# A change to a kernel

A Trainium2 kernel in Tile. Each change is traced through the code before it is run; then its result is given, and at the end why.

## The inputs

From the reference program:

~~~python
kernel_name = 'mk_prb_d2_jaxref_r4_7aa8d6'
~~~

The reference program's inputs, by name, type and shape:

~~~text
L0_attn_x: float32 [2, 2048, 256]
L0_attn_w_qkv: float32 [256, 768]
L0_attn_w_out: float32 [256, 256]
L0_ffn_w1: float32 [1024, 256]
L0_ffn_b1: float32 [1024]
L0_ffn_w2: float32 [256, 1024]
L0_ffn_b2: float32 [256]
L1_attn_time_mix_k: float32 [256]
L1_attn_time_mix_v: float32 [256]
L1_attn_time_mix_r: float32 [256]
L1_attn_W_k: float32 [256, 256]
L1_attn_W_v: float32 [256, 256]
L1_attn_W_r: float32 [256, 256]
L1_attn_W_o: float32 [256, 256]
L1_attn_time_decay: float32 [256]
L1_attn_time_first: float32 [256]
L1_ffn_router: float32 [256, 8]
L1_ffn_experts_gate: float32 [8, 256, 128]
L1_ffn_experts_up: float32 [8, 256, 128]
L1_ffn_experts_down: float32 [8, 128, 256]
L1_ffn_shared_gate: float32 [256, 256]
L1_ffn_shared_up: float32 [256, 256]
L1_ffn_shared_down: float32 [256, 256]
~~~

## The kernel

This version passes the check below. Parts that the changes do not touch are left out, as marked.

~~~python
from collections import deque
from contextlib import ExitStack
import numpy as np
import concourse.bass as bass
import concourse.tile as tile
from concourse import bass_isa, mybir
from concourse._compat import with_exitstack
from concourse.masks import make_identity
F32 = mybir.dt.float32
F32R = mybir.dt.float32r
F16 = mybir.dt.float16
I32 = mybir.dt.int32
U32 = mybir.dt.uint32
AF = mybir.ActivationFunctionType
ALU = mybir.AluOpType
AX = mybir.AxisListType
PSUM = bass.MemoryType.PSUM
DRAM = bass.MemoryType.DRAM
B, T, C = 2, 2048, 256
NH, HD = 16, 16
HID = 1024
NE = 8
ED = 128
P = 128
CH = 512
NT = CH // P
NCHUNK = B * T // CH
CT = 256
N2 = CT // P
CPB = T // CH
VW = NH * 17 + 15
EPS = 1e-5
NEG = -3.0e38
BOUND = 31.0
LAG = 2
PACE = 560.0
GROUPS = [(0, 4), (4, 7), (7, 8)]
PEQ = mybir.EngineType.PE
SPQ = mybir.EngineType.SP
INPUTS = [
# ... lines 41 to 46 left out
class Layer:
    def __init__(self, tc, io, out, ctx):
        self.tc, self.nc, self.io, self.out, self.ctx = tc, tc.nc, io, out, ctx
        self.V, self.S, self.G, self.PE = tc.nc.vector, tc.nc.scalar, tc.nc.gpsimd, tc.nc.tensor
        pool = lambda n, b, **k: ctx.enter_context(tc.tile_pool(name=n, bufs=b, **k))
        self.cp = pool("const", 1)
        self.sm = pool("small", 2)
        self.psS = pool("psS", 2, space=PSUM)
        self.psPV = pool("psPV", 1, space=PSUM)
        self.psM = pool("psM", 3, space=PSUM)
        self.dr = pool("dr", 1, space=DRAM)
    def mtile(self, name, dt=F32):
        n = CH if dt == F32 else 2 * CH
        return self.psM.tile([P, n], dt, tag="m", name=name)
    def const(self, name, shape, dt=F32):
        return self.cp.tile(shape, dt, tag=name, name=name)
    def setup(self):
        V, G, c, dr = self.V, self.G, self.const, self.dr
        self.id32 = c("id32", [P, P])
# ... lines 66 to 69 left out
        G.iota(self.iota, pattern=[[1, NE]], base=0, channel_multiplier=0, allow_small_or_imprecise_dtypes=True)
        self.iot = c("iot", [P, 40])
        G.iota(self.iot, pattern=[[1, 40]], base=0, channel_multiplier=0, allow_small_or_imprecise_dtypes=True)
# ... lines 73 to 77 left out
        self.xd = [dr.tile([CH, 2 * C], F16, name=f"xd{k}") for k in range(NCHUNK)]
        self.rd = [dr.tile([CH, C], F32, name=f"rd{k}") for k in range(NCHUNK)]
        self.x1d = [dr.tile([CH, C], F32, name=f"x1d{k}") for k in range(NCHUNK)]
        self.x2d = [dr.tile([CH, C], F32, name=f"x2d{k}") for k in range(NCHUNK)]
        self.cap = [CH * (b - a) for a, b in GROUPS]
        self.ntl = [-(-((2 * n + NE * (P - 1)) // P) // 2) * 2 for n in self.cap]
        self.xsd = [dr.tile([NE * (n + P), 2 * C], F16, name=f"xsd{k}") for k, n in enumerate(self.cap)]
        self.yd = [dr.tile([n * P, C], F32, name=f"yd{k}") for k, n in enumerate(self.ntl)]
    def col(self):
        self.nsc += 1
        return self.sc[:, self.nsc - 1 : self.nsc]
    def amax(self, i, src):
        V = self.V
        t = self.sm.tile([P, 1], F32, tag="am1", name="am1")
        V.tensor_reduce(t, src, AX.XY if len(src.shape) == 3 else AX.X, ALU.max, apply_absolute_value=True)
        V.tensor_tensor(self.am[:, i : i + 1], self.am[:, i : i + 1], t, ALU.max)
    def allmax(self, a, b):
        self.G.partition_all_reduce(self.amr[:, a:b], self.am[:, a:b], P, bass_isa.ReduceOp.absmax)
    def pow2(self, src):
        V = self.V
        e, r = self.col(), self.col()
        V.tensor_scalar(e, src, 1e-30, None, ALU.max)
        V.tensor_single_scalar(e.bitcast(I32), e.bitcast(I32), 0x7F800000, ALU.bitwise_and)
        V.reciprocal(r, e)
        return e, r
    def mulc(self, k, *xs):
        o = self.col()
        if len(xs) == 1:
            self.V.tensor_scalar(o, xs[0], k, None, ALU.mult)
        else:
            self.V.tensor_scalar(o, xs[0], xs[1], k, ALU.mult, ALU.mult)
            for x in xs[2:]:
                self.V.tensor_tensor(o, o, x, ALU.mult)
        return o
    def split(self, hi, lo, src, s, eng=None):
        if eng is self.S:
            self.S.activation(hi, src, AF.Copy, scale=s)
        elif eng is self.G:
            self.G.tensor_scalar(hi, src, s, 1.0, ALU.mult, ALU.mult)
        else:
            self.V.tensor_scalar(hi, src, s, None, ALU.mult)
        self.V.scalar_tensor_tensor(lo, src, s, hi, ALU.mult, ALU.subtract)
    def weights_a(self, st, p0):
        nc, V, S, G, PE, io, c = self.nc, self.V, self.S, self.G, self.PE, self.io, self.const
        w1 = st.tile([P, 8, C], F32, name="w1")
        nc.sync.dma_start(w1, io["L0_ffn_w1"].rearrange("(u p) d -> p u d", p=P))
        w2 = st.tile([P, 2, HID], F32, name="w2")
# ... lines 125 to 127 left out
        self.b2 = p0.tile([P, C], F32, name="b2")
        nc.sync.dma_start(self.b2, io["L0_ffn_b2"].partition_broadcast(P))
        wq = st.tile([P, 2, 3 * C], F32, name="wq")
        nc.sync.dma_start(wq, io["L0_attn_w_qkv"].rearrange("(u p) d -> p u d", p=P))
        id16 = st.tile([P, P], F16, name="id16")
        V.tensor_copy(id16, self.id32)
        s1 = st.tile([P, 8, C], F16, name="s1")
        S.activation(s1, w1, AF.Sign)
        s2 = st.tile([P, 2, HID], F16, name="s2")
        S.activation(s2, w2, AF.Sign)
        self.s1T = p0.tile([P, 2, HID], F16, name="s1T")
        self.s2T = p0.tile([P, 8, C], F16, name="s2T")
        for cc in range(2):
# ... lines 141 to 145 left out
        V.tensor_reduce(self.al1, w1, AX.X, ALU.add, apply_absolute_value=True)
        V.tensor_scalar(self.al1, self.al1, 1.0 / C, None, ALU.mult)
        al2 = c("al2", [P, 2])
        V.tensor_reduce(al2, w2, AX.X, ALU.add, apply_absolute_value=True)
# ... lines 150 to 162 left out
        self.sh = self.mulc(2.0**14, rh)
        V.tensor_scalar(al2, al2, self.mulc(2.0**-14 / HID, eh), None, ALU.mult)
        al2d = self.dr.tile([2, P], F32, name="al2d")
        nc.sync.dma_start(al2d.rearrange("u p -> p u"), al2)
        self.al2b = p0.tile([P, C], F32, name="al2b")
        nc.sync.dma_start(self.al2b, al2d.rearrange("u p -> (u p)").partition_broadcast(P))
        self.e0, self.r0 = self.pow2(self.amr[:, 2:3])
# ... lines 170 to 175 left out
    def weights_b(self, st):
        nc, V, S, G, PE, io, c = self.nc, self.V, self.S, self.G, self.PE, self.io, self.const
        wo = st.tile([P, 2, C], F32, name="wo")
# ... lines 179 to 186 left out
        W = {}
        for n in "kvro":
            W[n] = st.tile([P, 2, C], F32, name=f"W{n}")
# ... lines 190 to 192 left out
        gu = st.tile([P, NE + 2, 2, 2 * ED], F32, name="gu")
# ... lines 194 to 200 left out
        dn = st.tile([P, NE + 2, C], F32, name="dn")
# ... lines 202 to 206 left out
        om = self.sm.tile([P, 6], F32, tag="om", name="om")
# ... lines 208 to 222 left out
        self.ou = self.mulc(2.0**-17, self.e0, e1)
# ... lines 224 to 233 left out
        self.gts = self.mulc(2.0**-12, e3)
        e4, r4 = self.pow2(m(8))
        ws4 = self.mulc(2.0**11, r4)
        self.fu = self.mulc(2.0**-8, e3, e3, e4)
# ... lines 238 to 255 left out
        self.gu = c("guw", [P, NE + 2, 2, 2, 2 * ED], F16)
        self.dn = c("dnw", [P, NE + 2, 2, C], F16)
# ... lines 258 to 261 left out
    def layernorm(self, x, xn, name):
        V, G, wk = self.V, self.G, self.sm
        n = x.shape[1]
        st = wk.tile([P, n, 6], F32, tag="lnst", name=f"st{name}")
        mv = wk.tile([P, n, 2], F32, tag="lnmv", name=f"mv{name}")
        rs = wk.tile([P, n], F32, tag="lnrs", name=f"rs{name}")
# ... lines 268 to 272 left out
        for t in range(n):
            V.tensor_scalar(xn[:, t], x[:, t], mv[:, t, 0:1], rs[:, t : t + 1], ALU.subtract, ALU.mult)
    def halves(self, xhl, xn):
        self.S.copy(xhl[:, :, 0:C], xn)
        self.V.tensor_tensor(xhl[:, :, C:], xn, xhl[:, :, 0:C], ALU.subtract)
    def mm3(self, out, lh, ll, rh, rl, start, stop, **k):
        n = len(lh)
        seq = [(lh[i], rh[i]) for i in range(n)] + [(ll[i], rh[i]) for i in range(n)] + [(lh[i], rl[i]) for i in range(n)]
        for i, (a, b) in enumerate(seq):
            self.PE.matmul(out, a, b, start=start and i == 0, stop=stop and i == len(seq) - 1, **k)
    def prepare(self, c, xp):
        nc, V, G = self.nc, self.V, self.G
        x = xp.tile([P, NT, C], F32, tag="x", name=f"x{c}", bufs=3)
        nc.sync.dma_start(x, self.io["L0_attn_x"].flatten_outer_dims()[c * CH : (c + 1) * CH].rearrange("(t p) d -> p t d", p=P))
        xn = xp.tile([P, NT, C], F32, tag="xn", name=f"xn{c}", bufs=1)
        self.layernorm(x, xn, f"a{c}")
        xhl = xp.tile([P, NT, 2 * C], F16, tag="xhl", name=f"xhl{c}")
        self.halves(xhl, xn)
        xT = xp.tile([P, 4, CH], F16, tag="xT", name=f"xT{c}")
# ... lines 292 to 296 left out
        self.s0[c] = (x, xT, xp.tile([P, 8, 2, CH], F16, tag="h", name=f"h{c}"))
    def ffn_in(self, c, u, xp):
        S, PE = self.S, self.PE
        _, xT, h = self.s0[c]
        if u % 2 == 0:
            self.psh = self.psS.tile([P, 2, CH], F32, tag="s", name=f"psh{c}_{u}")
        ps = self.psh[:, u % 2]
        for k in range(4):
            PE.matmul(ps, self.s1T[:, k % 2, u * P : (u + 1) * P], xT[:, k], start=k == 0, stop=k == 3)
        hf = xp.tile([P, CH], F32, tag="hf", name=f"hf{c}_{u}", bufs=3)
        S.activation(hf, ps, AF.Gelu, bias=self.b1[:, u : u + 1], scale=self.al1[:, u : u + 1])
        self.split(h[:, u, 0], h[:, u, 1], hf, self.sh, self.G)
    def ffn_out(self, c, t, xp):
        V, G, PE = self.V, self.G, self.PE
        x, _, h = self.s0[c]
        ps = self.mtile(f"psr{c}_{t}")[:, 0:C]
        for u in range(8):
            for hl in range(2):
                PE.matmul(ps, h[:, u, hl, t * P : (t + 1) * P], self.s2T[:, u], start=u == 0 and hl == 0, stop=u == 7 and hl == 1)
        r = xp.tile([P, C], F32, tag="r", name=f"r{c}_{t}")
        V.tensor_tensor(r, ps, self.al2b, ALU.mult)
        G.tensor_tensor(r, r, x[:, t], ALU.add)
        self.nc.sync.dma_start(self.rd[c][t * P : (t + 1) * P], r)
    def stageA(self, c):
        nc, V, S, G, PE, wk = self.nc, self.V, self.S, self.G, self.PE, self.wk
        i = c % CPB
        ex = self.exact
        SD = F32 if ex else F16
        npk = 1 if ex else 2
        kTs, vs = [], []
        qT = [wk.tile([P, npk, CH], SD, tag="qT", name=f"qT{c}_{g}", bufs=6) for g in range(4)]
        xTs = {}
        def load(t):
            xTs[t] = wk.tile([P, 4, P], F16, tag="xTa", name=f"xTa{c}_{t}", bufs=2)
            nc.sync.dma_start_transpose(xTs[t], self.xd[c][t * P : (t + 1) * P])
        load(0)
        yield 0
        for t in range(NT):
# ... lines 335 to 338 left out
            kT = self.kv.tile([P, 4 * npk, P], SD, tag="kT", name=f"kT{nm}")
            v = self.kv.tile([P, VW], F32, tag="v", name=f"v{nm}")
# ... lines 341 to 352 left out
            ra = wk.tile([P, CH], F32, tag="ra", name=f"ra{nm}", bufs=1)
            rb = wk.tile([P, CH], F32, tag="rb", name=f"rb{nm}", bufs=1)
# ... lines 355 to 359 left out
            rot = wk.tile([P, CH], F32, tag="rot", name=f"rot{nm}", bufs=2)
# ... lines 361 to 366 left out
            else:
                S.activation(ra, rot, AF.Square)
                n2 = self.sm.tile([P, 2 * NH], F32, tag="n2", name=f"n2{nm}")
                V.tensor_reduce(n2, ra.rearrange("p (h e) -> p h e", e=16), AX.X, ALU.add)
                kr = self.sm.tile([P, NH], F32, tag="kr", name=f"kr{nm}")
# ... lines 372 to 384 left out
                bd = self.sm.tile([P, NH], F32, tag="bd", name=f"bd{nm}")
# ... lines 386 to 393 left out
        self.kTs[c], self.vs[c], self.qTs[c] = kTs, vs, qT
    def exact_rows(self, c, t, rq, rk, qT, kT, kTs):
        V, S, PE, wk = self.V, self.S, self.PE, self.wk
        nm = f"{c}_{t}"
# ... lines 398 to 401 left out
        V.tensor_copy(ks[:, :, 0:16], rk)
        def turn(src, dsts, w):
            ps = self.mtile(f"psx{nm}_{w}")
            for g in range(4):
                PE.transpose(ps[:, g * P : (g + 1) * P], src[:, 4 * g : 4 * g + 4, :].rearrange("p a b -> p (a b)"), self.id32)
            for g, dst in enumerate(dsts):
                V.tensor_copy(dst, ps[:, g * P : (g + 1) * P])
# ... lines 409 to 412 left out
        m = self.sm.tile([P, NH, CPB + 1], F32, tag="xm", name=f"xm{nm}")
        V.memset(m, NEG)
        for h in range(NH):
# ... lines 416 to 425 left out
            ra = wk.tile([P, P], F32, tag="ra", name=f"xd{nm}_{h}", bufs=1)
# ... lines 427 to 429 left out
        V.tensor_scalar(qs[:, :, 16:17], qs[:, :, 16:17], -1.0, None, ALU.mult)
        turn(qs, q, 2)
    def scores(self, c, g, j, a):
        V, S, G, PE, wk = self.V, self.S, self.G, self.PE, self.wk
        i, c0 = c % CPB, c - c % CPB
        qT, kT = self.qTs[c], self.kTs[c0 + j // NT][j % NT]
        q0 = max(0, j - i * NT) * P
        pr = 2 * g + a
        s = self.psS.tile([P, 2, CH], F32, tag="s", name=f"s{c}_{g}_{j}_{a}")
        for b in range(2):
            r, n, m = (slice(64 * a + 32 * b, 64 * a + 32 * b + 32), g, 0) if self.exact else (slice(64 * b, 64 * b + 64), pr, a)
            PE.matmul(s[:, b, q0:], kT[r, n, :], qT[g][r, m, q0:], start=True, stop=True)
        if self.exact and j >= i * NT:
            sd = s[:, :, q0 : q0 + P]
            V.tensor_tensor(sd, sd, self.maskT.unsqueeze(1).to_broadcast([P, 2, P]), ALU.add)
        p = wk.tile([P, 2, CH], F32, tag="p", name=f"p{c}_{g}_{j}_{a}", bufs=3)
        S.activation(p[:, :, q0:], s[:, :, q0:], AF.Exp)
        if j >= i * NT:
            pd = p[:, :, q0 : q0 + P]
            G.affine_select(pd, pd, pattern=[[0, 2], [1, P]], compare_op=ALU.is_ge, fill=0.0, base=0, channel_multiplier=-1)
        return p
    def weigh(self, c, g, j, a, p):
        V, PE, wk = self.V, self.PE, self.wk
        i, c0 = c % CPB, c - c % CPB
        nk = (i + 1) * NT
        v = self.vs[c0 + j // NT][j % NT]
        q0 = max(0, j - i * NT) * P
        if j == 0 and a == 0:
            self.pv = self.psPV.tile([P, CH], F32, tag="pv", name=f"pv{c}_{g}")
            if g == 0:
                self.o = wk.tile([P, NT, C], F32, tag="o", name=f"o{c}", bufs=1)
        pv, o = self.pv, self.o
        for b in range(2):
            h, r = 4 * g + 2 * a + b, 64 * a + 32 * b
            PE.matmul(pv[r : r + 32, q0:], v[:, 17 * h : 17 * h + 32], p[:, b, q0:], start=j == 0, stop=j == nk - 1, skip_group_check=True)
        if j < nk - 1 or a == 0:
            return
        oT = wk.tile([P, CH], F32, tag="oT", name=f"oT{c}_{g}", bufs=1)
        V.tensor_copy(oT, pv)
        ps = self.mtile(f"pso{c}_{g}")
        for t in range(NT):
            PE.transpose(ps[:, t * P : (t + 1) * P], oT[:, t * P : (t + 1) * P], self.id32)
        p4 = ps.rearrange("p (t h e) -> p t h e", t=NT, e=32)
        rc = self.sm.tile([P, NT, 4], F32, tag="rc", name=f"rc{c}_{g}")
        V.tensor_scalar(rc, p4[:, :, :, 16], 1e-30, None, ALU.max)
        V.reciprocal(rc, rc)
        for t in range(NT):
            V.tensor_tensor(
                o[:, t, 64 * g : 64 * g + 64].rearrange("p (h e) -> p h e", e=16), p4[:, t, :, 0:16],
                rc[:, t].unsqueeze(2).to_broadcast([P, 4, 16]), ALU.mult,
            )
    def stageC(self, c, o):
        nc, V, S, PE, wk = self.nc, self.V, self.S, self.PE, self.wk
        for t in range(NT):
            r = wk.tile([P, C], F32, tag="r0", name=f"r0{c}_{t}", bufs=2)
            nc.sync.dma_start(r, self.rd[c][t * P : (t + 1) * P])
            oT = wk.tile([P, 2, 2 * P], F16, tag="oTs", name=f"oTs{c}_{t}", bufs=1)
            ps = self.mtile(f"psoc{c}_{t}")
            for cc in range(2):
                PE.transpose(ps[:, cc * P : (cc + 1) * P], o[:, t, cc * P : (cc + 1) * P], self.id32)
            self.split(oT[:, 0], oT[:, 1], ps[:, 0:C], self.so, S)
            yield 250
            ps = self.mtile(f"psx1{c}_{t}")[:, 0:C]
            f = lambda hl: [oT[:, hl, cc * P : (cc + 1) * P] for cc in range(2)]
            w = lambda hl: [self.wo[:, hl, cc] for cc in range(2)]
            self.mm3(ps, f(0), f(1), w(0), w(1), True, True)
            V.scalar_tensor_tensor(r, ps, self.ou, r, ALU.mult, ALU.add)
            nc.sync.dma_start(self.x1d[c][t * P : (t + 1) * P], r)
            yield 650
    def stageD(self, c, hf):
        nc, V, S, G, PE, wk = self.nc, self.V, self.S, self.G, self.PE, self.wk
        first = c % CPB == 0 and hf == 0
        nm = f"{c}_{hf}"
        grp = next(k for k, (a, b) in enumerate(GROUPS) if a <= c < b)
        cap, SR = self.cap[grp], self.cap[grp] + P
        n0 = (c - GROUPS[grp][0]) * NT + hf * N2
        t2 = lambda tag, shape=(P, 2, CT), dt=F32, bufs=1: wk.tile(list(shape), dt, tag=tag, name=f"{tag}{nm}", bufs=bufs)
        small = lambda n, sh, dt=F32: self.sm.tile(sh, dt, tag=n, name=f"{n}{nm}")
        rows = slice(hf * CT, (hf + 1) * CT)
        x1 = t2("x1", (P, N2, C))
        nc.sync.dma_start(x1, self.x1d[c][rows].rearrange("(t p) d -> p t d", p=P))
        if n0 == 0:
            V.memset(self.cnt, 0.0)
        if first:
            V.memset(self.carry, 0.0)
            V.memset(self.carry[:, 0, :], NEG)
        yield 0
        xn = t2("xn2", (P, N2, C))
        self.layernorm(x1, xn, f"b{nm}")
        xhl = t2("xhl2", (P, N2, 2 * C), F16)
        self.halves(xhl, xn)
        xT = t2("xT2", (P, 4, CT), F16)
# ... lines 522 to 535 left out
        mx, pb, sm = small("rmx", [P, N2]), small("rpb", [P, N2, NE]), small("rsm", [P, N2])
# ... lines 537 to 544 left out
        m8, i8 = small("rm8", [P, N2, 8]), small("ri8", [P, N2, 8], U32)
        for t in range(N2):
            V.max(m8[:, t], pb[:, t])
            V.max_index(i8[:, t], m8[:, t], pb[:, t])
        tl = slice(n0, n0 + N2)
        ei, cf, rk = self.ei[:, tl], self.cf[:, tl], self.rk[:, tl]
        V.tensor_copy(ei, i8[:, :, 0:2])
        V.tensor_scalar(ei, ei, 7.0, None, ALU.min)
        V.tensor_copy(cf, m8[:, :, 0:2])
        oh = small("roh", [P, N2 * 2, NE])
        ef = ei.rearrange("p t k -> p (t k)").unsqueeze(2).to_broadcast([P, N2 * 2, NE])
        V.tensor_tensor(oh, self.iota.unsqueeze(1).to_broadcast([P, N2 * 2, NE]), ef, ALU.is_equal)
        oa = small("roa", [P, N2, NE], F16)
        o4 = oh.rearrange("p (t k) e -> p t k e", k=2)
        V.tensor_tensor(oa, o4[:, :, 0], o4[:, :, 1], ALU.add)
        yield 0
        ps = self.mtile(f"psrk{nm}")
        for m, mat in enumerate((self.below, self.ones)):
            PE.matmul(ps[:, m * N2 * NE : (m + 1) * N2 * NE], mat, oa.rearrange("p t e -> p (t e)"), start=True, stop=True)
        rr = small("rrr", [P, N2, NE])
        for t in range(N2):
            V.tensor_tensor(rr[:, t], ps[:, t * NE : (t + 1) * NE], self.cnt, ALU.add)
            V.tensor_tensor(self.cnt, self.cnt, ps[:, (N2 + t) * NE : (N2 + t + 1) * NE], ALU.add)
        for t in range(N2):
            V.tensor_tensor(o4[:, t], o4[:, t], rr[:, t].unsqueeze(1).to_broadcast([P, 2, NE]), ALU.mult)
        V.tensor_reduce(rk.rearrange("p t k -> p (t k)"), oh, AX.X, ALU.add)
        V.tensor_scalar(rk, rk, float(cap - 1), None, ALU.min)
        po = small("rpo", [P, N2 * 2], I32)
        V.scalar_tensor_tensor(po, ei.rearrange("p t k -> p (t k)"), float(SR), rk.rearrange("p t k -> p (t k)"), ALU.mult, ALU.add)
        for t in range(N2):
            for k in range(2):
                G.indirect_dma_start(self.xsd[grp], bass.IndirectOffsetOnAxis(ap=po[:, 2 * t + k : 2 * t + k + 1], axis=0), xhl[:, t], None)
# ... lines 577 to 582 left out
        for m, (n, dst) in enumerate((("k", kS), ("v", vS), ("r", eR))):
            ms = wk.tile([P, 2, 2, CT], F16, tag="ms", name=f"ms{nm}{n}", bufs=2)
            mf = wk.tile([P, 2, CT], F32, tag="so", name=f"mf{nm}{n}", bufs=1)
# ... lines 586 to 606 left out
        po = Pt[:, :, 0:CT]
# ... lines 608 to 617 left out
        S.activation(sn, sn, AF.Exp, scale=-1.0)
# ... lines 619 to 625 left out
        S.activation(d1, d1, AF.Exp, scale=-1.0)
# ... lines 627 to 649 left out
        th = t2("kS")
        S.activation(f(th), pg[0], AF.Tanh, scale=self.gts)
# ... lines 652 to 654 left out
        hT = t2("ms", (P, 2, 2, CT), F16, 2)
# ... lines 656 to 658 left out
        for t in range(N2):
            tok = slice(t * P, (t + 1) * P)
            a = acc[:, t * C : (t + 1) * C]
            self.mm3(a, [hT[:, 0, u, tok] for u in range(2)], [hT[:, 1, u, tok] for u in range(2)], [self.dn[:, NE + u, 0] for u in range(2)], [self.dn[:, NE + u, 1] for u in range(2)], t == 0, False, skip_group_check=True)
            self.mm3(a, [yh[:, u, tok] for u in range(2)], [yl[:, u, tok] for u in range(2)], [self.wyo[:, 0, u] for u in range(2)], [self.wyo[:, 1, u] for u in range(2)], False, True, skip_group_check=True)
        V.scalar_tensor_tensor(f(xn), acc, self.fu, f(x1), ALU.mult, ALU.add)
        nc.sync.dma_start(self.x2d[c][rows].rearrange("(t p) d -> p t d", p=P), xn)
        yield 2600
    def stageE(self, grp):
        nc, V, S, G, PE, wk = self.nc, self.V, self.S, self.G, self.PE, self.wk
        cap, SR, ntl = self.cap[grp], self.cap[grp] + P, self.ntl[grp]
        nt = cap // P
        one = lambda n, sh, dt=F32: self.cp.tile(sh, dt, tag=n, name=f"{n}{grp}{self.exact}")
# ... lines 672 to 687 left out
        of, oi = one("eof", [P, 40]), one("eoi", [P, 40], I32)
# ... lines 689 to 700 left out
        _, at = nc.values_load_multi_w_load_instructions(ti[0:1, 0:NE], engines=[SPQ], min_val=0, max_val=NE * SR - P)
# ... lines 702 to 705 left out
        ei = self.ei[:, 0:nt].rearrange("p t k -> p (t k)")
# ... lines 707 to 711 left out
        cf = one(f"ecf{grp}", [P, nt * 2])
        V.tensor_copy(cf, self.cf[:, 0:nt].rearrange("p t k -> p (t k)"))
        yield 0
        xs = {}
        def load(i):
            if i % 8 == 0:
                n = min(8, ntl - i)
                _, self.off = nc.values_load_multi_w_load_instructions(oi[0:1, i : i + n], engines=[SPQ], min_val=0, max_val=NE * SR - P)
            xs[i] = wk.tile([P, 4, P], F16, tag="xe", name=f"xe{grp}_{i}", bufs=4)
            nc.sync.dma_start_transpose(xs[i], self.xsd[grp][bass.ds(self.off[i % 8], P), :])
# ... lines 722 to 724 left out
        hs = None
        for i in range(0, ntl + 2, 2):
            if i < ntl:
# ... lines 728 to 733 left out
                ps = self.mtile(f"pse{grp}_{i}")
                p4 = ps.rearrange("p (t k n) -> p t k n", t=2, k=2)
                ids = [self.eid[(i + t) % 8] for t in range(2)]
                for t in range(2):
                    x = xs.pop(i + t)
                    for k in range(2):
                        w = lambda hl: [self.gu[:, bass.ds(ids[t], 1), hl, cc, k * ED : (k + 1) * ED].rearrange("p a b -> p (a b)") for cc in range(2)]
                        self.mm3(p4[:, t, k], w(0), w(1), [x[:, cc] for cc in range(2)], [x[:, 2 + cc] for cc in range(2)], True, True)
                th = wk.tile([P, 2, P], F32, tag="eth", name=f"eth{grp}_{i}", bufs=2)
                S.activation(th, p4[:, :, 0], AF.Tanh, scale=self.gts)
                V.scalar_tensor_tensor(th, th, 1.0, p4[:, :, 0], ALU.add, ALU.mult)
                V.tensor_tensor(th, th, p4[:, :, 1], ALU.mult)
                hT = wk.tile([P, 2, 2 * P], F16, tag="ehT", name=f"ehT{grp}_{i}", bufs=2)
                self.split(hT[:, 0], hT[:, 1], th.rearrange("p a b -> p (a b)"), 2.0**-26, S)
                yield 1400
            if hs is not None:
                j, hp, idp = hs
                ps = self.mtile(f"psy{grp}_{j}")
                for t in range(2):
                    tok = slice(t * P, (t + 1) * P)
                    w = lambda hl: self.dn[:, bass.ds(idp[t], 1), hl].rearrange("p a b -> p (a b)")
                    self.mm3(ps[:, t * C : (t + 1) * C], [hp[:, 0, tok]], [hp[:, 1, tok]], [w(0)], [w(1)], True, True)
                ys = wk.tile([P, 2, C], F32, tag="ys", name=f"ys{grp}_{j}", bufs=2)
                S.activation(ys.rearrange("p a b -> p (a b)"), ps, AF.Copy, scale=self.fu)
                nc.sync.dma_start(self.yd[grp][j * P : (j + 2) * P].rearrange("(t p) d -> p t d", p=P), ys)
                yield 650
            hs = (i, hT, ids)
        for n in range(nt):
            c, r = GROUPS[grp][0] + n // NT, (n % NT) * P
            x2 = wk.tile([P, C], F32, tag="x2", name=f"x2{grp}_{n}", bufs=2)
            nc.sync.dma_start(x2, self.x2d[c][r : r + P])
            ys = []
            for k in range(2):
                y = wk.tile([P, C], F32, tag=f"yg{k}", name=f"yg{k}{grp}_{n}", bufs=1)
# ... lines 768 to 774 left out
    def run(self):
        tc, nc, V, G = self.tc, self.nc, self.V, self.G
        self.setup()
        self.s0 = {}
        with tc.tile_pool(name="p0", bufs=1) as p0, tc.tile_pool(name="xp", bufs=2) as xp:
            with tc.tile_pool(name="wsta", bufs=1) as st:
                self.weights_a(st, p0)
                self.prepare(0, xp)
            with tc.tile_pool(name="wstb", bufs=1) as st:
# ... lines 784 to 799 left out
        self.cnt = c("cnt", [P, NE])
# ... lines 801 to 804 left out
        self.ones = c("ones", [P, P], F16)
        V.memset(self.ones, 1.0)
        self.below = c("below", [P, P], F16)
        G.affine_select(self.below, self.ones, pattern=[[1, P]], compare_op=ALU.is_ge, fill=0.0, base=-1, channel_multiplier=-1)
        nt = max(self.cap) // P
        self.ei, self.cf, self.rk = c("ei", [P, nt, 2]), c("cf", [P, nt, 2]), c("rk", [P, nt, 2])
# ... lines 811 to 815 left out
        self.wk = self.ctx.enter_context(tc.tile_pool(name="work", bufs=1))
        self.kv = self.ctx.enter_context(tc.tile_pool(name="kv", bufs=T // P))
        self.body(False)
        bm = self.sm.tile([P, NH], F32, name="bm")
        G.partition_all_reduce(bm, self.bmax, P, bass_isa.ReduceOp.max)
        flag = self.sm.tile([P, 1], F32, name="flag")
        V.tensor_reduce(flag, bm, AX.X, ALU.max)
        V.tensor_single_scalar(flag, flag, 8 * BOUND, ALU.is_le)
        fi = self.sm.tile([P, 1], I32, name="fi")
# ... lines 825 to 837 left out
    def body(self, exact):
        self.exact = exact
        self.kTs, self.vs, self.qTs = {}, {}, {}
        for _ in self.stageA(0):
            pass
        rest, side = deque(), deque()
        nxt = None
        def step():
# ... lines 846 to 853 left out
            if r is None:
                q.popleft()
                return 0
            return r
        def weigh(c, g, j, a, p):
            self.weigh(c, g, j, a, p)
            if g == 3 and a == 1 and j == (c % CPB + 1) * NT - 1:
                rest.append(self.stageC(c, self.o))
                rest.extend(self.stageD(c, h) for h in range(2))
                for k, (_, b) in enumerate(GROUPS):
                    if b == c + 1:
                        rest.append(k)
        self.turn = 0
        late, credit = [], 0.0
        for c in range(NCHUNK):
            nk = (c % CPB + 1) * NT
            units = [(g, j, a) for g in range(4) for j in range(nk) for a in range(2)]
            last = (c + 1) % CPB == 0
            first = len(units) - 2 * nk + 12 if last else 2
            steps = 17 if exact else 18
            nxt = self.stageA(c + 1) if c + 1 < NCHUNK else None
            done = 0
            for n, (g, j, a) in enumerate(units):
                late.append((c, g, j, a, self.scores(c, g, j, a)))
                if len(late) > LAG:
                    weigh(*late.pop(0))
                if nxt is not None and n >= first:
# ... lines 881 to 899 left out
def emit(ctx: ExitStack, tc: tile.TileContext, io, out):
    Layer(tc, io, out, ctx).run()
def rope_tables():
    inv = (np.float32(1.0) / np.float32(10000.0) ** (np.arange(0, HD, 2, dtype=np.float32) / np.float32(HD))).astype(np.float32)
    f = np.outer(np.arange(T, dtype=np.float32), inv).astype(np.float32)
    cos, sin = np.cos(f), np.sin(f)
    t = np.zeros((2, T, HD), np.float32)
    t[0, :, 0::2] = cos
    t[0, :, 1::2] = cos
    t[1, :, 0::2] = -sin
    t[1, :, 1::2] = sin
    return t
def kernel(**inputs):
    import concourse.bacc as bacc
    from concourse.bass_utils import run_bass_kernel_spmd
    nc = bacc.Bacc("TRN2", target_bir_lowering=False, num_devices=1)
    arrays = {n: np.ascontiguousarray(inputs[n]) for n in INPUTS}
    arrays["tables"] = rope_tables()
    io = {n: nc.dram_tensor(f"in_{n}", a.shape, mybir.dt.from_np(a.dtype), kind="ExternalInput").ap() for n, a in arrays.items()}
    out = nc.dram_tensor("out", (B, T, C), F32, kind="ExternalOutput").ap()
    with tile.TileContext(nc) as tc:
        emit(tc, io, out)
    r = run_bass_kernel_spmd(nc, [{f"in_{n}": a for n, a in arrays.items()}], core_ids=[0])
    return r.results[0]["out"]
~~~

## The check

Each version is built for the chip and then run in the instruction-level simulator with its race detector on. The run must end, and the outputs must be finite and agree with the reference within bounds. A version can fail by a data race, a semaphore race, a deadlock, NaN or inf, wrong values, a read of memory that it has not written, or a refusal by the build. The simulator fills memory that was never written with NaN and refuses most reads of bytes that still belong to an earlier tile. Tile gives a tile its slot at its first write; tiles of one tag take their slots in the order in which the code first writes them, while other ready work may be reordered; a deadlock over slots is found when the kernel is built.

## Change 1, to the kernel above

~~~diff
--- before.py
+++ after.py
@@ -34,7 +34,8 @@
 BOUND = 31.0
 LAG = 2
 PACE = 560.0
-GROUPS = [(0, 4), (4, 7), (7, 8)]
+GROUPS = [(0, 4), (4, 7)]
+BLOCKS = [(c, 0, NT) for c in range(NCHUNK - 1)] + [(NCHUNK - 1, 0, N2), (NCHUNK - 1, N2, N2)]
 PEQ = mybir.EngineType.PE
 SPQ = mybir.EngineType.SP
 INPUTS = [
@@ -429,85 +430,96 @@
         V.tensor_reduce(qs[:, :, 16:17], m, AX.X, ALU.max)
         V.tensor_scalar(qs[:, :, 16:17], qs[:, :, 16:17], -1.0, None, ALU.mult)
         turn(qs, q, 2)
-    def scores(self, c, g, j, a):
+    def slot(self, b, nh):
+        return b if nh == 2 else b % 2 * 2 + b // 2
+    def scores(self, blk, g, j, a):
         V, S, G, PE, wk = self.V, self.S, self.G, self.PE, self.wk
-        i, c0 = c % CPB, c - c % CPB
-        qT, kT = self.qTs[c], self.kTs[c0 + j // NT][j % NT]
-        q0 = max(0, j - i * NT) * P
-        pr = 2 * g + a
-        s = self.psS.tile([P, 2, CH], F32, tag="s", name=f"s{c}_{g}_{j}_{a}")
-        for b in range(2):
-            r, n, m = (slice(64 * a + 32 * b, 64 * a + 32 * b + 32), g, 0) if self.exact else (slice(64 * b, 64 * b + 64), pr, a)
-            PE.matmul(s[:, b, q0:], kT[r, n, :], qT[g][r, m, q0:], start=True, stop=True)
-        if self.exact and j >= i * NT:
+        c, t0, nq = blk
+        c0, f0 = c - c % CPB, (c % CPB) * NT + t0
+        kT = self.kTs[c0 + j // NT][j % NT]
+        q0, qw, nh = max(0, j - f0) * P, nq * P, 2 * NT // nq
+        s = self.psS.tile([P, nh, qw], F32, tag="s", name=f"s{c}_{t0}_{g}_{j}_{a}")
+        for b in range(nh):
+            h = nh * a + b
+            r, n, m = (slice(32 * h, 32 * h + 32), g, 0) if self.exact else (slice(64 * (h % 2), 64 * (h % 2) + 64), 2 * g + h // 2, h // 2)
+            PE.matmul(s[:, self.slot(b, nh), q0:], kT[r, n, :], self.qTs[c][g][r, m, t0 * P + q0 : t0 * P + qw], start=True, stop=True)
+        if self.exact and j >= f0:
             sd = s[:, :, q0 : q0 + P]
-            V.tensor_tensor(sd, sd, self.maskT.unsqueeze(1).to_broadcast([P, 2, P]), ALU.add)
-        p = wk.tile([P, 2, CH], F32, tag="p", name=f"p{c}_{g}_{j}_{a}", bufs=3)
+            V.tensor_tensor(sd, sd, self.maskT.unsqueeze(1).to_broadcast([P, nh, P]), ALU.add)
+        p = wk.tile([P, nh, qw], F32, tag="p", name=f"p{c}_{t0}_{g}_{j}_{a}", bufs=3)
         S.activation(p[:, :, q0:], s[:, :, q0:], AF.Exp)
-        if j >= i * NT:
+        if j >= f0:
             pd = p[:, :, q0 : q0 + P]
-            G.affine_select(pd, pd, pattern=[[0, 2], [1, P]], compare_op=ALU.is_ge, fill=0.0, base=0, channel_multiplier=-1)
+            G.affine_select(pd, pd, pattern=[[0, nh], [1, P]], compare_op=ALU.is_ge, fill=0.0, base=0, channel_multiplier=-1)
         return p
-    def weigh(self, c, g, j, a, p):
+    def weigh(self, blk, g, j, a, p):
         V, PE, wk = self.V, self.PE, self.wk
-        i, c0 = c % CPB, c - c % CPB
-        nk = (i + 1) * NT
+        c, t0, nq = blk
+        c0, f0 = c - c % CPB, (c % CPB) * NT + t0
+        nk, q0, qw, nh = f0 + nq, max(0, j - f0) * P, nq * P, 2 * NT // nq
         v = self.vs[c0 + j // NT][j % NT]
-        q0 = max(0, j - i * NT) * P
         if j == 0 and a == 0:
-            self.pv = self.psPV.tile([P, CH], F32, tag="pv", name=f"pv{c}_{g}")
+            self.pv = self.psPV.tile([P, CH], F32, tag="pv", name=f"pv{c}_{t0}_{g}")
             if g == 0:
-                self.o = wk.tile([P, NT, C], F32, tag="o", name=f"o{c}", bufs=1)
+                self.o = wk.tile([P, nq, C], F32, tag="o", name=f"o{c}_{t0}", bufs=1)
         pv, o = self.pv, self.o
-        for b in range(2):
-            h, r = 4 * g + 2 * a + b, 64 * a + 32 * b
-            PE.matmul(pv[r : r + 32, q0:], v[:, 17 * h : 17 * h + 32], p[:, b, q0:], start=j == 0, stop=j == nk - 1, skip_group_check=True)
-        if j < nk - 1 or a == 0:
+        for b in range(nh):
+            k = nh * a + b
+            h, r = 4 * g + k, 32 * k
+            PE.matmul(pv[r : r + 32, q0:qw], v[:, 17 * h : 17 * h + 32], p[:, self.slot(b, nh), q0:], start=j == 0, stop=j == nk - 1, skip_group_check=True)
+        if j < nk - 1 or nh * (a + 1) < 4:
             return
-        oT = wk.tile([P, CH], F32, tag="oT", name=f"oT{c}_{g}", bufs=1)
-        V.tensor_copy(oT, pv)
-        ps = self.mtile(f"pso{c}_{g}")
-        for t in range(NT):
+        oT = wk.tile([P, CH], F32, tag="oT", name=f"oT{c}_{t0}_{g}", bufs=1)
+        V.tensor_copy(oT[:, 0:qw], pv[:, 0:qw])
+        ps = self.mtile(f"pso{c}_{t0}_{g}")
+        for t in range(nq):
             PE.transpose(ps[:, t * P : (t + 1) * P], oT[:, t * P : (t + 1) * P], self.id32)
-        p4 = ps.rearrange("p (t h e) -> p t h e", t=NT, e=32)
-        rc = self.sm.tile([P, NT, 4], F32, tag="rc", name=f"rc{c}_{g}")
+        p4 = ps[:, 0:qw].rearrange("p (t h e) -> p t h e", t=nq, e=32)
+        rc = self.sm.tile([P, nq, 4], F32, tag="rc", name=f"rc{c}_{t0}_{g}")
         V.tensor_scalar(rc, p4[:, :, :, 16], 1e-30, None, ALU.max)
         V.reciprocal(rc, rc)
-        for t in range(NT):
+        for t in range(nq):
             V.tensor_tensor(
                 o[:, t, 64 * g : 64 * g + 64].rearrange("p (h e) -> p h e", e=16), p4[:, t, :, 0:16],
                 rc[:, t].unsqueeze(2).to_broadcast([P, 4, 16]), ALU.mult,
             )
-    def stageC(self, c, o):
+    def stageC(self, blk, o):
         nc, V, S, PE, wk = self.nc, self.V, self.S, self.PE, self.wk
-        for t in range(NT):
-            r = wk.tile([P, C], F32, tag="r0", name=f"r0{c}_{t}", bufs=2)
-            nc.sync.dma_start(r, self.rd[c][t * P : (t + 1) * P])
-            oT = wk.tile([P, 2, 2 * P], F16, tag="oTs", name=f"oTs{c}_{t}", bufs=1)
-            ps = self.mtile(f"psoc{c}_{t}")
+        c, t0, nq = blk
+        if nq < NT:
+            x1 = self.x1[c, t0 // N2] = wk.tile([P, N2, C], F32, tag="x1", name=f"x1{c}_{t0}", bufs=1)
+        for t in range(nq):
+            rows = slice((t0 + t) * P, (t0 + t + 1) * P)
+            r = wk.tile([P, C], F32, tag="r0", name=f"r0{c}_{t0}_{t}", bufs=2)
+            nc.sync.dma_start(r, self.rd[c][rows])
+            oT = wk.tile([P, 2, 2 * P], F16, tag="oTs", name=f"oTs{c}_{t0}_{t}", bufs=1)
+            ps = self.mtile(f"psoc{c}_{t0}_{t}")
             for cc in range(2):
                 PE.transpose(ps[:, cc * P : (cc + 1) * P], o[:, t, cc * P : (cc + 1) * P], self.id32)
             self.split(oT[:, 0], oT[:, 1], ps[:, 0:C], self.so, S)
             yield 250
-            ps = self.mtile(f"psx1{c}_{t}")[:, 0:C]
+            ps = self.mtile(f"psx1{c}_{t0}_{t}")[:, 0:C]
             f = lambda hl: [oT[:, hl, cc * P : (cc + 1) * P] for cc in range(2)]
             w = lambda hl: [self.wo[:, hl, cc] for cc in range(2)]
             self.mm3(ps, f(0), f(1), w(0), w(1), True, True)
-            V.scalar_tensor_tensor(r, ps, self.ou, r, ALU.mult, ALU.add)
-            nc.sync.dma_start(self.x1d[c][t * P : (t + 1) * P], r)
+            V.scalar_tensor_tensor(x1[:, t] if nq < NT else r, ps, self.ou, r, ALU.mult, ALU.add)
+            if nq == NT:
+                nc.sync.dma_start(self.x1d[c][rows], r)
             yield 650
     def stageD(self, c, hf):
         nc, V, S, G, PE, wk = self.nc, self.V, self.S, self.G, self.PE, self.wk
         first = c % CPB == 0 and hf == 0
         nm = f"{c}_{hf}"
-        grp = next(k for k, (a, b) in enumerate(GROUPS) if a <= c < b)
-        cap, SR = self.cap[grp], self.cap[grp] + P
-        n0 = (c - GROUPS[grp][0]) * NT + hf * N2
+        grp = next((k for k, (a, b) in enumerate(GROUPS) if a <= c < b), None)
+        n0 = 0 if grp is None else (c - GROUPS[grp][0]) * NT + hf * N2
         t2 = lambda tag, shape=(P, 2, CT), dt=F32, bufs=1: wk.tile(list(shape), dt, tag=tag, name=f"{tag}{nm}", bufs=bufs)
         small = lambda n, sh, dt=F32: self.sm.tile(sh, dt, tag=n, name=f"{n}{nm}")
         rows = slice(hf * CT, (hf + 1) * CT)
-        x1 = t2("x1", (P, N2, C))
-        nc.sync.dma_start(x1, self.x1d[c][rows].rearrange("(t p) d -> p t d", p=P))
+        if (c, hf) in self.x1:
+            x1 = self.x1[c, hf]
+        else:
+            x1 = t2("x1", (P, N2, C))
+            nc.sync.dma_start(x1, self.x1d[c][rows].rearrange("(t p) d -> p t d", p=P))
         if n0 == 0:
             V.memset(self.cnt, 0.0)
         if first:
@@ -547,7 +559,7 @@
             V.max(m8[:, t], pb[:, t])
             V.max_index(i8[:, t], m8[:, t], pb[:, t])
         tl = slice(n0, n0 + N2)
-        ei, cf, rk = self.ei[:, tl], self.cf[:, tl], self.rk[:, tl]
+        ei, cf = self.ei[:, tl], self.cf[:, tl]
         V.tensor_copy(ei, i8[:, :, 0:2])
         V.tensor_scalar(ei, ei, 7.0, None, ALU.min)
         V.tensor_copy(cf, m8[:, :, 0:2])
@@ -558,22 +570,26 @@
         o4 = oh.rearrange("p (t k) e -> p t k e", k=2)
         V.tensor_tensor(oa, o4[:, :, 0], o4[:, :, 1], ALU.add)
         yield 0
-        ps = self.mtile(f"psrk{nm}")
-        for m, mat in enumerate((self.below, self.ones)):
-            PE.matmul(ps[:, m * N2 * NE : (m + 1) * N2 * NE], mat, oa.rearrange("p t e -> p (t e)"), start=True, stop=True)
-        rr = small("rrr", [P, N2, NE])
-        for t in range(N2):
-            V.tensor_tensor(rr[:, t], ps[:, t * NE : (t + 1) * NE], self.cnt, ALU.add)
-            V.tensor_tensor(self.cnt, self.cnt, ps[:, (N2 + t) * NE : (N2 + t + 1) * NE], ALU.add)
-        for t in range(N2):
-            V.tensor_tensor(o4[:, t], o4[:, t], rr[:, t].unsqueeze(1).to_broadcast([P, 2, NE]), ALU.mult)
-        V.tensor_reduce(rk.rearrange("p t k -> p (t k)"), oh, AX.X, ALU.add)
-        V.tensor_scalar(rk, rk, float(cap - 1), None, ALU.min)
-        po = small("rpo", [P, N2 * 2], I32)
-        V.scalar_tensor_tensor(po, ei.rearrange("p t k -> p (t k)"), float(SR), rk.rearrange("p t k -> p (t k)"), ALU.mult, ALU.add)
-        for t in range(N2):
-            for k in range(2):
-                G.indirect_dma_start(self.xsd[grp], bass.IndirectOffsetOnAxis(ap=po[:, 2 * t + k : 2 * t + k + 1], axis=0), xhl[:, t], None)
+        if grp is None:
+            cw = small("rcw", [P, N2, NE])
+            for t in range(N2):
+                V.tensor_tensor(o4[:, t], o4[:, t], m8[:, t, 0:2].unsqueeze(2).to_broadcast([P, 2, NE]), ALU.mult)
+            V.tensor_tensor(cw, o4[:, :, 0], o4[:, :, 1], ALU.add)
+            xe = [xT[:, :, t * P : (t + 1) * P] for t in range(N2)]
+            xo = xn
+            for e in range(NE):
+                ids = [e, e]
+                th = self.expert_in(f"{nm}_{e}", xe, ids, [cw[:, t, e : e + 1] for t in range(N2)])
+                yield 1300
+                hT = self.expert_turn(f"{nm}_{e}", th)
+                yield 250
+                ps = self.expert_out(f"{nm}_{e}", hT, ids)
+                f = lambda x: x.rearrange("p a b -> p (a b)")
+                V.scalar_tensor_tensor(f(xo), ps, self.fu, f(x1 if e == 0 else xo), ALU.mult, ALU.add)
+                yield 650
+            x1 = xo
+        else:
+            self.dispatch(grp, nm, n0, oa, o4, xhl)
         yield 100
         prev = x32[:, :, 0:CT]
         df = t2("d1")
@@ -662,8 +678,66 @@
             self.mm3(a, [hT[:, 0, u, tok] for u in range(2)], [hT[:, 1, u, tok] for u in range(2)], [self.dn[:, NE + u, 0] for u in range(2)], [self.dn[:, NE + u, 1] for u in range(2)], t == 0, False, skip_group_check=True)
             self.mm3(a, [yh[:, u, tok] for u in range(2)], [yl[:, u, tok] for u in range(2)], [self.wyo[:, 0, u] for u in range(2)], [self.wyo[:, 1, u] for u in range(2)], False, True, skip_group_check=True)
         V.scalar_tensor_tensor(f(xn), acc, self.fu, f(x1), ALU.mult, ALU.add)
-        nc.sync.dma_start(self.x2d[c][rows].rearrange("(t p) d -> p t d", p=P), xn)
+        dst = self.out.flatten_outer_dims()[c * CH : (c + 1) * CH] if grp is None else self.x2d[c]
+        nc.sync.dma_start(dst[rows].rearrange("(t p) d -> p t d", p=P), xn)
         yield 2600
+    def expert_in(self, nm, xs, ids, coef=None):
+        V, S, wk = self.V, self.S, self.wk
+        ps = self.mtile(f"pse{nm}")
+        p4 = ps.rearrange("p (t k n) -> p t k n", t=2, k=2)
+        for t in range(2):
+            w = lambda hl: [self.expert(self.gu, ids[t])[:, hl, cc] for cc in range(2)]
+            self.mm3(ps[:, t * C : (t + 1) * C], [xs[t][:, cc] for cc in range(2)], [xs[t][:, 2 + cc] for cc in range(2)], w(0), w(1), True, True)
+        th = wk.tile([P, 2, P], F32, tag="eth", name=f"eth{nm}", bufs=2)
+        S.activation(th, p4[:, :, 0], AF.Tanh, scale=self.gts)
+        V.scalar_tensor_tensor(th, th, 1.0, p4[:, :, 0], ALU.add, ALU.mult)
+        if coef is None:
+            V.tensor_tensor(th, th, p4[:, :, 1], ALU.mult)
+        else:
+            for t in range(2):
+                V.scalar_tensor_tensor(th[:, t], th[:, t], coef[t], p4[:, t, 1], ALU.mult, ALU.mult)
+        return th
+    def expert(self, w, i):
+        if isinstance(i, int):
+            return w[:, i]
+        x = w[:, bass.ds(i, 1)]
+        return x.rearrange("p e a b c -> p (e a) b c") if len(x.shape) == 5 else x.rearrange("p e a b -> p (e a) b")
+    def expert_turn(self, nm, th):
+        ps = self.mtile(f"pth{nm}")
+        for t in range(2):
+            self.PE.transpose(ps[:, t * P : (t + 1) * P], th[:, t], self.id32)
+        hT = self.wk.tile([P, 2, 2 * P], F16, tag="ehT", name=f"ehT{nm}", bufs=2)
+        self.split(hT[:, 0], hT[:, 1], ps[:, 0 : 2 * P], 2.0**-26, self.S)
+        return hT
+    def expert_out(self, nm, hT, ids):
+        ps = self.mtile(f"psy{nm}")
+        for t in range(2):
+            tok = slice(t * P, (t + 1) * P)
+            w = lambda hl: [self.expert(self.dn, ids[t])[:, hl]]
+            self.mm3(ps[:, t * C : (t + 1) * C], [hT[:, 0, tok]], [hT[:, 1, tok]], w(0), w(1), True, True)
+        return ps
+    def dispatch(self, grp, nm, n0, oa, o4, xhl):
+        V, G, PE = self.V, self.G, self.PE
+        cap, SR = self.cap[grp], self.cap[grp] + P
+        tl = slice(n0, n0 + N2)
+        ei, rk = self.ei[:, tl], self.rk[:, tl]
+        small = lambda n, sh, dt=F32: self.sm.tile(sh, dt, tag=n, name=f"{n}{nm}")
+        ps = self.mtile(f"psrk{nm}")
+        for m, mat in enumerate((self.below, self.ones)):
+            PE.matmul(ps[:, m * N2 * NE : (m + 1) * N2 * NE], mat, oa.rearrange("p t e -> p (t e)"), start=True, stop=True)
+        rr = small("rrr", [P, N2, NE])
+        for t in range(N2):
+            V.tensor_tensor(rr[:, t], ps[:, t * NE : (t + 1) * NE], self.cnt, ALU.add)
+            V.tensor_tensor(self.cnt, self.cnt, ps[:, (N2 + t) * NE : (N2 + t + 1) * NE], ALU.add)
+        for t in range(N2):
+            V.tensor_tensor(o4[:, t], o4[:, t], rr[:, t].unsqueeze(1).to_broadcast([P, 2, NE]), ALU.mult)
+        V.tensor_reduce(rk.rearrange("p t k -> p (t k)"), o4.rearrange("p t k e -> p (t k) e"), AX.X, ALU.add)
+        V.tensor_scalar(rk, rk, float(cap - 1), None, ALU.min)
+        po = small("rpo", [P, N2 * 2], I32)
+        V.scalar_tensor_tensor(po, ei.rearrange("p t k -> p (t k)"), float(SR), rk.rearrange("p t k -> p (t k)"), ALU.mult, ALU.add)
+        for t in range(N2):
+            for k in range(2):
+                G.indirect_dma_start(self.xsd[grp], bass.IndirectOffsetOnAxis(ap=po[:, 2 * t + k : 2 * t + k + 1], axis=0), xhl[:, t], None)
     def stageE(self, grp):
         nc, V, S, G, PE, wk = self.nc, self.V, self.S, self.G, self.PE, self.wk
         cap, SR, ntl = self.cap[grp], self.cap[grp] + P, self.ntl[grp]
@@ -731,33 +805,19 @@
                 for k in (i + 2, i + 3):
                     if k < ntl:
                         load(k)
-                ps = self.mtile(f"pse{grp}_{i}")
-                p4 = ps.rearrange("p (t k n) -> p t k n", t=2, k=2)
                 ids = [self.eid[(i + t) % 8] for t in range(2)]
-                for t in range(2):
-                    x = xs.pop(i + t)
-                    for k in range(2):
-                        w = lambda hl: [self.gu[:, bass.ds(ids[t], 1), hl, cc, k * ED : (k + 1) * ED].rearrange("p a b -> p (a b)") for cc in range(2)]
-                        self.mm3(p4[:, t, k], w(0), w(1), [x[:, cc] for cc in range(2)], [x[:, 2 + cc] for cc in range(2)], True, True)
-                th = wk.tile([P, 2, P], F32, tag="eth", name=f"eth{grp}_{i}", bufs=2)
-                S.activation(th, p4[:, :, 0], AF.Tanh, scale=self.gts)
-                V.scalar_tensor_tensor(th, th, 1.0, p4[:, :, 0], ALU.add, ALU.mult)
-                V.tensor_tensor(th, th, p4[:, :, 1], ALU.mult)
-                hT = wk.tile([P, 2, 2 * P], F16, tag="ehT", name=f"ehT{grp}_{i}", bufs=2)
-                self.split(hT[:, 0], hT[:, 1], th.rearrange("p a b -> p (a b)"), 2.0**-26, S)
+                th = self.expert_in(f"{grp}_{i}", [xs.pop(i), xs.pop(i + 1)], ids)
                 yield 1400
             if hs is not None:
-                j, hp, idp = hs
-                ps = self.mtile(f"psy{grp}_{j}")
-                for t in range(2):
-                    tok = slice(t * P, (t + 1) * P)
-                    w = lambda hl: self.dn[:, bass.ds(idp[t], 1), hl].rearrange("p a b -> p (a b)")
-                    self.mm3(ps[:, t * C : (t + 1) * C], [hp[:, 0, tok]], [hp[:, 1, tok]], [w(0)], [w(1)], True, True)
+                j, tp, idp = hs
+                hT = self.expert_turn(f"{grp}_{j}", tp)
+                yield 250
+                ps = self.expert_out(f"{grp}_{j}", hT, idp)
                 ys = wk.tile([P, 2, C], F32, tag="ys", name=f"ys{grp}_{j}", bufs=2)
                 S.activation(ys.rearrange("p a b -> p (a b)"), ps, AF.Copy, scale=self.fu)
                 nc.sync.dma_start(self.yd[grp][j * P : (j + 2) * P].rearrange("(t p) d -> p t d", p=P), ys)
                 yield 650
-            hs = (i, hT, ids)
+            hs = (i, th, ids)
         for n in range(nt):
             c, r = GROUPS[grp][0] + n // NT, (n % NT) * P
             x2 = wk.tile([P, C], F32, tag="x2", name=f"x2{grp}_{n}", bufs=2)
@@ -855,26 +915,28 @@
                 q.popleft()
                 return 0
             return r
-        def weigh(c, g, j, a, p):
-            self.weigh(c, g, j, a, p)
-            if g == 3 and a == 1 and j == (c % CPB + 1) * NT - 1:
-                rest.append(self.stageC(c, self.o))
-                rest.extend(self.stageD(c, h) for h in range(2))
+        def weigh(blk, g, j, a, p):
+            self.weigh(blk, g, j, a, p)
+            c, t0, nq = blk
+            if g == 3 and (a + 1) * (2 * NT // nq) == 4 and j == (c % CPB) * NT + t0 + nq - 1:
+                rest.append(self.stageC(blk, self.o))
+                rest.extend(self.stageD(c, h) for h in range(t0 // N2, (t0 + nq) // N2))
                 for k, (_, b) in enumerate(GROUPS):
                     if b == c + 1:
                         rest.append(k)
-        self.turn = 0
+        self.turn, self.x1 = 0, {}
         late, credit = [], 0.0
-        for c in range(NCHUNK):
-            nk = (c % CPB + 1) * NT
-            units = [(g, j, a) for g in range(4) for j in range(nk) for a in range(2)]
+        for blk in [(c, 0, NT) for c in range(NCHUNK)] if exact else BLOCKS:
+            c, t0, nq = blk
+            nk = (c % CPB) * NT + t0 + nq
+            units = [(g, j, a) for g in range(4) for j in range(nk) for a in range(nq // 2)]
             last = (c + 1) % CPB == 0
             first = len(units) - 2 * nk + 12 if last else 2
-            steps = 17 if exact else 18
+            steps = 18
             nxt = self.stageA(c + 1) if c + 1 < NCHUNK else None
             done = 0
             for n, (g, j, a) in enumerate(units):
-                late.append((c, g, j, a, self.scores(c, g, j, a)))
+                late.append((blk, g, j, a, self.scores(blk, g, j, a)))
                 if len(late) > LAG:
                     weigh(*late.pop(0))
                 if nxt is not None and n >= first:
~~~

### Trace

1. Inventory, in diff order.
   - `GROUPS` drops (7,8). `BLOCKS` splits chunk 7 into (7,0,2) and (7,2,2).
   - `scores`: PSUM tag "s" becomes [P,nh,qw], "p" likewise, with a `slot` permutation.
   - `weigh`: "pv", "o", "oT", "rc" and mtile take width qw.
   - `stageC`: for nq<NT the result goes into SBUF tile "x1" instead of `x1d`.
   - `stageD`: grp may be None, x1 may come from `self.x1`, and eight dense experts use "eth", "ehT" and mtile. The output goes to `out`. Dispatch moves to a method.
   - `expert_in`, `expert`, `expert_turn`, `expert_out` are new. `stageE` uses them and keeps `th` in `hs`.
   - `body`: loop over blocks, `self.x1 = {}`, steps 18.

2. Score tiles. For nq=4, nh=2 and qw=512: `slot(b,2)` is b, h=2a+b, h%2=b, h//2=a, which equals the old indices. For nq=2, nh=4 and qw=256, the tile is 4*256*4 = 4096 bytes, two banks, the same as before. Slots for b=0,1,2,3 are 0,2,1,3. Bank 0 holds b=0 and b=2, both on rows 0-63; bank 1 holds b=1 and b=3, both on rows 64-127. Could two row tiles meet in one bank? The PSUM page of the Trainium skill calls that a collision; `b % 2 * 2 + b // 2` keeps each row tile in its own bank. The second `start=True` in a bank clears bits, not data, and each group is a single matmul.

3. Causal arithmetic. Block (7,0,2): f0=12, nk=14. At j=0 q0=0; at j=13 q0=128, with q columns 128:256. Block (7,2,2): f0=14, nk=16; at j=15 q0=128 and q columns are 384:512. Widths agree with s[...,128:]. The mask pattern [[0,4],[1,128]] fits pd [P,4,128].

4. `weigh`. Units with a in range(1) give k=0..3 and r=0,32,64,96. At j=0 q0=0, so all of pv[:,0:256] is started. `nh * (a + 1) < 4` is 2<4 for a=0 in a full block and false in the half block. Only `pv[:, 0:qw]` is copied and only nq transposes run, so the unwritten half of pv or oT is never read. `p4` is taken from ps[:,0:256] with t=2, h=4, e=32.

5. Queueing at block ends. The trigger for block (7,0) is j=12+0+2-1=13, the last j. `range(t0 // N2, (t0 + nq) // N2)` gives hf 0, then 1. The keys (7,0) and (7,1) match `(c, hf) in self.x1`. Each x1 half is written for t=0 and 1 before its stageD, which follows it in `rest`. The queue order C(7,0), D(7,0), C(7,2), D(7,1) means the single "x1" slot is read out before its next writer is coded. In exact mode the blocks are full, `self.x1` is reset, and `x1d` is written and read as before.

6. "o" has one slot. `o7_2` is first written after 16 units of the second block, while stageC(7,0) reads `o7_0`. Could stageC be coded far too late? Chunk 5 after chunk 4 has the same distance of 16 units, with only 32 units before it against 56 here. The credit lines of `body` are left out; a short lag leaves two more mtile slots for stageC's transposes. Nothing printed shows a lag long enough to fill all three.

7. stageD with grp None. n0=0 overwrites `self.ei[:,0:2]`, `self.cf[:,0:2]` and cnt. stageE(1) must read them first. Its integer precedes C(7,0) in `rest`, and C(7,0) has four yields before D(7,0); stageE copies `self.cf` before an early `yield 0`. The dispatch code of `step` is left out, but group 0 against chunk 4 has the same pattern with the same order.

8. Coefficients. o4 is one-hot times m8[:,t,k]; cw sums k, giving [P,2,8]. `oa` is computed before that multiply. `expert_in` now puts tokens on partitions: stationary xT[:,cc,tok] [128,128], moving w [128,256], output 256 fp32 columns per t, 512 in all, one bank. Gate is columns 0:128, up is 128:256, matching the (t k n) view. So `cw[:, t, e : e + 1]` is a per-token scalar on the right axis. The vector operations have one PSUM tensor each. The exact layout of xT is in the left-out lines of stageD; its [P,4,CT] shape agrees with hi0, hi1, lo0, lo1.

9. `expert`: gu with ds is 5-D, becomes [P,2,2,256], and [:,hl,cc] is [P,256]. dn with ds is 4-D, becomes [P,2,256]. Merging a size-1 dimension is harmless. Integer ids take w[:,i]. `expert_out` gets lists from w. Transposes are fp32 into fp32 PSUM with id32.

10. Accumulation. e=0: xo = ps*fu + x1; later xo = ps*fu + xo in place, same elements. xo is xn, whose halves were already taken. The final line writes xn from `acc` and x1=xn elementwise. The coefficient multiplies a linear stage, so it commutes with dn.

11. Shared tag "eth", two slots. stageE can hold th(i) and th(i+2) at once, and D(7,0) may add a third. Can this jam? If D codes `expert_in` after E's, th_D waits for th(i), read by E's `expert_turn`. Under alternation E's turn is next: pse_D holds one mtile slot, pth_i takes another, th(i) frees. If instead D's turn were coded before E's, pth_D would need th_D, which needs pth_i, which is first written after pth_D: a cycle.

12. Which order occurs? `self.turn` with two queues indicates alternation, but `step` is left out. Under alternation with both at three steps per trip, the three phases are: E in, D in, E turn; E in, D turn, E turn; and E in, D out, E turn, D in. In the second, D in precedes the next E in, so th_D has a slot and D's turn frees it. None closes the cycle. "ehT" has at most one live tile per generator, which fits two slots.

13. Output. `dst` is out rows 3584..4095; stageE(1) covers chunks 4-6 only, so the rows are disjoint. Each half writes its own 256 rows. `rcw` costs 64 bytes per buffer; other tags keep or shrink their size.

14. Weighing. Indices, banks and widths close. The riskiest access is the third "eth" tile beside stageE's two; E's `hT = self.expert_turn(f"{grp}_{j}", tp)` as the next step frees it, provided the queues alternate. The forecast is a pass, with a slot deadlock as the leftover risk.

Verdict before the run: it passes the check (chance of passing: 73 in 100).

### Result

The version passed the check.

## Why change 1 passed

A near version produced NaN or inf:

~~~text
output 0 (2, 2048, 256): relative error nan (under 2e-2 is asked for); farthest at (1, 1536, 0): nan for -0.2421412169933319; 131072 of 1048576 elements are not finite
~~~

From that version to this one:

~~~diff
--- before.py
+++ after.py
@@ -679,5 +679,6 @@
             self.mm3(a, [yh[:, u, tok] for u in range(2)], [yl[:, u, tok] for u in range(2)], [self.wyo[:, 0, u] for u in range(2)], [self.wyo[:, 1, u] for u in range(2)], False, True, skip_group_check=True)
         V.scalar_tensor_tensor(f(xn), acc, self.fu, f(x1), ALU.mult, ALU.add)
-        nc.sync.dma_start(self.x2d[c][rows].rearrange("(t p) d -> p t d", p=P), xn)
+        dst = self.out.flatten_outer_dims()[c * CH : (c + 1) * CH] if grp is None else self.x2d[c]
+        nc.sync.dma_start(dst[rows].rearrange("(t p) d -> p t d", p=P), xn)
         yield 2600
     def expert_in(self, nm, xs, ids, coef=None):
~~~

Dropping `(7, 8)` from `GROUPS` leaves `stageE` with chunks 0 to 6, so nothing carries chunk 7 from `x2d` to `out`. Its expert sum is now formed inside `stageD`: `x1 if e == 0 else xo` adds eight experts onto the residual, and `x1 = xo` passes it to the last addition. The finished rows therefore have to leave from `stageD`, which `dst = self.out.flatten_outer_dims()[c * CH : (c + 1) * CH] if grp is None else self.x2d[c]` does for both halves.

The near version keeps `self.x2d[c][rows]` as destination for every chunk. Rows 3584 to 4095 of `out` then have no writer. The message fits exactly: the farthest element is (1, 1536, 0), flat row 2048 + 1536 = 3584, and 512 x 256 = 131072 elements are not finite. The NaN is the simulator's fill of unwritten memory, a rule of the check. The before kernel wrote `x2d` too and was protected by the group (7, 8), whose `stageE` read it.

The order of the `eth` and mtile slots is a separate risk. It depends on `step`, which is left out; the pass shows that the build found no deadlock there.

On a chip. No chip run of this version is shown, and a pass in the simulator leaves that open.

The trace in hindsight. The forecast was right. Step 13 decided it: `dst` is out rows 3584..4095 while stageE(1) covers chunks 4 to 6. It tested only that the rows are disjoint and did not say that chunk 7 has no other writer of `out`, so the risk that the near run shows is closed by its facts but never named; step 14 ranked "eth" first instead. Steps 6, 7 and 12 rested on left-out lines of `body`, `stageE` and `step`: the lag, the reads of `ei`, and alternation of the queues. The pass settles that neither "o" nor "eth" deadlocks and that group 1's routing is read soundly in the simulator.

To carry over. When a change takes a block of work out of the list that drives a later stage, check each output row range that stage wrote and find its new writer, beyond checking that the new writes do not overlap the old ones.
